# A change to a kernel

A Trainium2 kernel in raw Bass. Each change is traced through the code before it is run; then its result is given, and at the end why.

## The inputs

From the reference program:

~~~python
kernel_name = 'mk_sandwich_d2_jaxref_r8_2b9d07'
~~~

The reference program's inputs, by name, type and shape:

~~~text
L0_attn_x: float32 [2, 2048, 128]
L0_attn_W_qkv: float32 [384, 128]
L0_attn_b_qkv: float32 [384]
L0_ffn_router_w: float32 [8, 128]
L0_ffn_w_fc: float32 [8, 512, 128]
L0_ffn_w_proj: float32 [8, 128, 512]
L0_ffn_shared_fc: float32 [512, 128]
L0_ffn_shared_proj: float32 [128, 512]
L1_attn_W_q: float32 [128, 128]
L1_attn_b_q: float32 [128]
L1_attn_W_k: float32 [128, 128]
L1_attn_b_k: float32 [128]
L1_attn_W_v: float32 [128, 128]
L1_attn_b_v: float32 [128]
L1_attn_W_a: float32 [128, 128]
L1_attn_b_a: float32 [128]
L1_ffn_wqkv: float32 [2, 128, 1536]
L1_ffn_q_scale: float32 [2, 64]
L1_ffn_k_scale: float32 [2, 64]
L1_ffn_wo: float32 [2, 512, 128]
L1_ffn_ln_g: float32 [2, 128]
L1_ffn_ln_b: float32 [2, 128]
L1_ffn_w1: float32 [2, 128, 682]
L1_ffn_b1: float32 [2, 682]
L1_ffn_w2: float32 [2, 341, 128]
L1_ffn_b2: float32 [2, 128]
~~~

## The kernel

This version passes the check below. Parts that the changes do not touch are left out, as marked.

~~~python
from contextlib import ExitStack
import numpy as np
import concourse.bass as bass
from concourse import mybir
ALU = mybir.AluOpType
ACT = mybir.ActivationFunctionType
F32 = mybir.dt.float32
BF16 = mybir.dt.bfloat16
F32R = mybir.dt.float32r
AX = mybir.AxisListType.X
P = 128
B, N = 2, 2048
G = 512
NIT = N // G
NC = G // P
E, FF = 8, 512
NF = FF // P
NE = E + 1
H, DH, W = 8, 64, 64
INNER = H * DH
NM = INNER // P
DEPTH = 2
HID = 341
HC = [P, P, HID - 2 * P]
# ... lines 25 to 31 stand in the diff
    c["ident"] = np.eye(P, dtype=np.float32)
    c["mean_w"] = np.full((P, P), 1.0 / P, np.float32)
    c["center_w"] = (np.eye(P) - 1.0 / P).astype(np.float32)
    d = i[None, :] - i[:, None]
    c["decay"] = (np.where(d >= 0, ALPHA ** np.maximum(d, 0), 0.0) / np.sqrt(P)).astype(np.float32)
    c["qdecay"] = np.broadcast_to(ALPHA ** (i + 1.0) / np.sqrt(P), (P, P)).astype(np.float32)
# ... lines 38 to 44 stand in the diff
    before = np.where(k >= q, 0.0, NEG)
    rest = np.concatenate([np.concatenate([own, before], 1), np.concatenate([before, own], 1)], 0)
    first = rest.copy()
    first[:W, W:] = NEG
    c["band"] = np.stack([np.tile(first, (1, 4)), np.tile(rest, (1, 4))], 1).astype(np.float32)
    half = np.arange(0, DH, 2, dtype=np.float32)
    inv = (1.0 / np.float32(10000.0) ** (half / np.float32(DH))).astype(np.float32)
    t = np.arange(N, dtype=np.float32)
    fr = (t[:, None] * inv[None, :]).astype(np.float32)
    base = ((half + np.float32(0.4 * DH)) / np.float32(1.4 * DH)).astype(np.float32)
    power = ((t - N // 2) / np.float32(W // 2)).astype(np.float32)
# ... lines 56 to 60 left out
    c["rot"] = np.stack([lay(cos * sc, False), lay(sin * sc, True), lay(cos / sc, False), lay(sin / sc, True)], 1).astype(np.float32)
    return c
def sandwich_kernel(nc, a, out):
    with ExitStack() as ctx:
        def sb(name, shape, dt=F32):
            return ctx.enter_context(nc.sbuf_tensor(name, shape, dt))
        def sem(name):
            return ctx.enter_context(nc.semaphore(name))
        def sems(phase, names, streams=B):
            return {n: [nc.alloc_semaphore(f"{phase}_{n}_{b}") for b in range(streams)] for n in names.split()}
# ... lines 71 to 73 left out
        NS, PASSES = 2 * B, NIT // 2
        bank = [[ctx.enter_context(nc.psum_tensor(f"bank{b}{i}", [P, G], F32)) for i in range(4)] for b in range(B)]
        two = [(bank[t % B][t // B * 2], bank[t % B][t // B * 2 + 1]) for t in range(NS)]
# ... lines 77 to 82 left out
        cen = {w: sb(f"{w}_cen", [P, B, G]) for w in ("pre", "post")}
        sq = {w: sb(f"{w}_sq", [P, B, G]) for w in ("pre", "post")}
        xn = {w: sb(f"{w}_xn", [P, B, G]) for w in ("pre", "post")}
        sq4 = [sq[w][:, b, :] for w in sq for b in range(B)]
# ... lines 87 to 90 left out
        def group(it, t):
            return t % B, bass.ds((2 * it + t // B) * G, G)
        KEPT, INPUT = INNER + 2 * HID + 3 * P, 2 * 8 * P + INNER
        wl = sb("wl", [P, DEPTH, KEPT])
        wi_hi, wi_lo = (sb(name, [P, INPUT], F32R) for name in ("wi_hi", "wi_lo"))
        def scope():
            stack = ctx.enter_context(ExitStack())
            return stack, lambda name, shape, dt=F32: stack.enter_context(nc.sbuf_tensor(name, shape, dt))
# ... lines 99 to 105 left out
        def ln_names(pre):
            return " ".join(f"{pre}_{s}" for s in LN.split())
        def ln_pe_center(pe, S, pre, t, n, src, psum):
            pe.wait_ge(S[f"{pre}_in"][t], n)
            nc.tensor.matmul(psum[:, :], center_w[:, :], src, start=True, stop=True).then_inc(S[f"{pre}_cen"][t], 1)
        def ln_act_square(act, S, pre, t, n, psum, to):
            act.wait_ge(S[f"{pre}_cen"][t], n)
            nc.scalar.activation(to, psum[:, :], ACT.Square).then_inc(S[f"{pre}_sq"][t], 1)
        def ln_pe_var(pe, S, pre, t, n, psum, squares):
            pe.wait_ge(S[f"{pre}_sq"][t], n)
            nc.tensor.matmul(psum[:, :], mean_w[:, :], squares, start=True, stop=True).then_inc(S[f"{pre}_var"][t], 1)
        def ln_act_rstd(act, S, pre, t, n, psum, to):
            act.wait_ge(S[f"{pre}_var"][t], n)
            nc.scalar.activation(to, psum[:, :], ACT.Ln, bias=eps[:, :]).then_inc(S[f"{pre}_rstd"][t], 1)
            act.wait_ge(S[f"{pre}_rstd"][t], 2 * n - 1)
            nc.scalar.activation(to, to, ACT.Exp, scale=-0.5).then_inc(S[f"{pre}_rstd"][t], 1)
        def ln_dve_scale(dve, S, pre, t, n, dst, psum, rstd):
            dve.wait_ge(S[f"{pre}_rstd"][t], 2 * n)
# ... lines 124 to 130 stand in the diff
        s_moe = sem("s_moe")
        s_set = sem("s_set")
        s_layers = sem("s_layers")
        s_input = sem("s_input")
        s_rot = sem("s_rot")
        s_band = sem("s_band")
        vec = sb("vec", [P, DEPTH, 13])
        pair_ones = sb("pair_ones", [P, P])
        eps6 = sb("eps6", [P, 1])
        ten_ln2 = sb("ten_ln2", [P, 1])
        zero = sb("zero", [P, 1])
        causal = sb("causal", [P, P])
        w_g = sb("w_g", [P, 4 * P])
        b_g = sb("b_g", [P, 3])
        nb_gate = sb("nb_gate", [P, 1])
        b_v = sb("b_v", [P, P])
        experts_scope, sbe = scope()
        wfc = sbe("wfc", [P, NE * FF])
# ... lines 149 to 157 left out
        with nc.Block() as block:
            @block.sync
            def _(sp):
                def load_x(half):
                    for b in range(B):
                        cols = slice(half * N // 2, (half + 1) * N // 2)
                        sp.dma_start(x[:, b, cols], a["xT"][:, b * N:(b + 1) * N][:, cols]).then_inc(s_x, 16)
                load_x(0)
                for t, name in loads0:
                    sp.dma_start(t[:, :], a[name]).then_inc(s_loaded, 16)
                sp.dma_start(w_a[:, :], a["wqkvT"]).then_inc(s_loaded, 16)
# ... lines 169 to 184 left out
            def _(dve):
                nc.vector.memset(eps[:, :], 1e-5).then_inc(s_set, 1)
                nc.vector.memset(eps6[:, :], 1e-6).then_inc(s_set, 1)
                nc.vector.memset(zero[:, :], 0.0).then_inc(s_set, 1)
                nc.vector.memset(ten_ln2[:, :], float(10 * np.log(2.0))).then_inc(s_set, 1)
                dve.wait_ge(s_loaded, 16 * (len(loads0) + 3))
                nc.vector.tensor_copy(ident_bf[:, :], ident[:, :]).then_inc(s_set, 1)
        S = sems("lin", ln_names("pre") + " qkT qk qg kv kvb kw scores dstate probs o " + ln_names("post") + " done", NS)
# ... lines 193 to 196 left out
        kv = [kvs[:, t, :, :] for t in range(NS)]
# ... lines 198 to 201 left out
        with nc.Block() as block:
            @block.tensor
            def _(pe):
                with pe.Fori(0, PASSES) as it:
                    n = it + 1
                    for t in range(NS):
                        b, cols = group(it, t)
# ... lines 209 to 214 left out
                        nc.tensor.matmul(two[t][1][:, :], w_a[:, P:2 * P], xn4[t], start=True, stop=True).then_inc(S["qk"][t], 1)
# ... lines 216 to 248 left out
            def _(dve):
# ... lines 250 to 281 left out
            def _(act):
                nc.scalar.preload_act_table_set(LN_EXP)
                with act.Fori(0, PASSES) as it:
# ... lines 285 to 289 left out
                    for t in range(NS):
                        act.wait_ge(S["qk"][t], n)
                        nc.scalar.activation(qT[t], two[t][0][:, :], ACT.Identity, bias=b_qk[:, 0:1]).then_inc(S["qkT"][t], 1)
                        nc.scalar.activation(kT[t], two[t][1][:, :], ACT.Identity, bias=b_qk[:, 1:2]).then_inc(S["qkT"][t], 1)
                    for t in range(NS):
                        act.wait_ge(S["kvb"][t], 2 * n)
                        nc.scalar.activation(chunks(kw[t]), kv[t][:, :, 0:P], ACT.Copy, scale=kdecay[:, 0:1]).then_inc(S["kw"][t], 1)
# ... lines 297 to 299 left out
                    for t in range(NS):
                        ln_act_square(act, S, "post", t, n, two[t][0], sq4[t])
                    for t in range(NS):
                        ln_act_rstd(act, S, "post", t, n, two[t][1], sq4[t])
            @block.gpsimd
            def _(pool):
                for t in range(NS):
                    nc.gpsimd.sem_inc(S["pre_in"][t], 1)
                pool.wait_ge(s_x, 2 * 16 * B)
                for t in range(NS):
                    nc.gpsimd.sem_inc(S["pre_in"][t], PASSES - 1)
                with pool.Fori(0, PASSES) as it:
                    n = it + 1
                    for t in range(NS):
                        pool.wait_ge(S["qkT"][t], 2 * n)
                        nc.gpsimd.tensor_tensor(chunks(qg[t]), chunks(qT[t]), over_chunks(qdecay), ALU.mult).then_inc(S["qg"][t], 1)
                    for t in range(NS):
                        b, cols = group(it, t)
                        pool.wait_ge(S["post_out"][t], n)
# ... lines 319 to 333 stand in the diff
        HALVES = range(0, NF // 2), range(NF // 2, NF)
        PRE_CENTER, PRE_VAR = 4, 6
        def started(q):
            return not isinstance(q, int) or q > 0
        with nc.Block() as block:
            @block.tensor
            def _(pe):
                def hidden(b, q, k, chunks=range(NF)):
                    e = ORDER[k]
                    for j in chunks:
                        if started(q) or j >= 2:
                            pe.wait_ge(S["relu"][b], q * NF + j - 1)
                        product(bank[b][j % 2][:, :], w_hi[:, e * FF + j * P:e * FF + (j + 1) * P],
                                w_lo[:, e * FF + j * P:e * FF + (j + 1) * P], in_hi[:, b, :], in_lo[:, b, :]
                                ).then_inc(S["fc"][b], 1)
                def project(b, q, k, part=range(NC)):
                    if part[0] == 0:
                        if started(q):
                            pe.wait_ge(S["acc"][b], q)
                        pe.wait_ge(S["hid"][b], q * NF + NF)
# ... lines 354 to 357 left out
                    if part[-1] == NC - 1:
                        mm.then_inc(S["proj"][b], 1)
                def pre_center(b, g, first=False):
                    if not first:
                        pe.wait_ge(S["sub"][b], g)
                    nc.tensor.matmul(bank[b][3][:, :], center_w[:, :], x[:, b, tok(g)], start=True, stop=True
                                     ).then_inc(S["pre_cen"][b], 1)
# ... lines 365 to 369 left out
                def logits(b, n):
                    pe.wait_ge(S["done"][b], n)
                    for c in range(NC):
                        mm = nc.tensor.matmul(bank[b][3][:, c * E:(c + 1) * E], xn["pre"][:, b, c * P:(c + 1) * P],
                                              router[:, :], start=True, stop=True)
# ... lines 375 to 409 left out
                for b in range(B):
                    pe.wait_ge(S["in_lo"][b], 1)
                    pe.wait_ge(S["w_lo"][0], 1)
                    hidden(b, 0, 0)
                project(0, 0, 0)
                pe.wait_ge(S["w_lo"][0], NE)
                with pe.Fori(0, NIT - 1) as it:
                    n = it + 1
                    experts(it, True)
                    for b in range(B):
                        turn(b, it, it + 2)
                        if b == 0:
                            pe.wait_ge(S["in_lo"][0], n + 1)
# ... lines 423 to 425 left out
                    pe.wait_ge(S["in_lo"][1], n + 1)
# ... lines 427 to 430 left out
                experts(NIT - 1, False)
                for b in range(B):
                    turn(b, NIT - 1, NIT)
                for b in range(B):
                    post_center(b, NIT)
                for b in range(B):
# ... lines 437 to 473 stand in the diff
                def square(b, q, chunks=range(NF)):
                    for j in chunks:
                        dve.wait_ge(S["relu"][b], q * NF + j + 1)
                        if started(q) and j == 0:
                            dve.wait_ge(S["proj"][b], q)
                        nc.vector.tensor_tensor(hid[:, b, j, :], relu[:, b, j, :], relu[:, b, j, :], ALU.mult
                                                ).then_inc(S["hid"][b], 1)
# ... lines 481 to 483 left out
                def scale(w, b, n):
                    dve.wait_ge(S[f"{w}_rstd"][b], 2 * n)
                    nc.vector.tensor_tensor(xn[w][:, b, :], cen[w][:, b, :], sq[w][:, b, :], ALU.mult
                                            ).then_inc(S[f"{w}_out"][b], 1)
                def rest(b, n):
                    dve.wait_ge(S["in_hi"][b], n)
                    nc.vector.tensor_tensor(in_lo[:, b, :], xn["pre"][:, b, :], in_hi[:, b, :].bitcast(F32), ALU.subtract
                                            ).then_inc(S["in_lo"][b], 1)
                def start_sum(b, q, g):
                    dve.wait_ge(S["proj"][b], q + 1)
                    if started(q):
                        dve.wait_ge(S["accT"][b], g)
                        dve.wait_ge(S["acc"][b], q)
                    nc.vector.tensor_copy(acc[:, b, :, :], bank[b][2][:, :].rearrange("p (c d) -> p c d", c=NC)
                                          ).then_inc(S["acc"][b], 1)
                def combine(b, g, k):
                    q = g * NE + k
# ... lines 501 to 513 stand in the diff
                    for k in range(1, NE):
                        q = g * NE + k
                        square(0, q)
                        combine(1, g, k - 1)
                        square(1, q)
                        for b in range(B):
                            if more and k == PRE_CENTER + 1:
                                keep("pre", b, g + 2)
                            if more and k == NE - 1:
                                dve.wait_ge(S["fc"][b], (g + 1) * NE * NF)
# ... lines 524 to 538 left out
                with dve.Fori(0, NIT - 1) as it:
# ... lines 540 to 546 left out
                    for b in range(B):
                        dve.wait_ge(S["done"][b], n)
# ... lines 549 to 552 left out
                for b in range(B):
                    dve.wait_ge(S["done"][b], NIT)
                    scale("post", b, NIT)
            @block.scalar
            def _(act):
                nc.scalar.preload_act_table_set(LN_EXP)
                def rectify(b, q, chunks=range(NF)):
                    for j in chunks:
                        act.wait_ge(S["fc"][b], q * NF + j + 1)
                        if started(q):
                            act.wait_ge(S["hid"][b], q * NF + j - NF + 1)
                        nc.scalar.activation(relu[:, b, j, :], bank[b][j % 2][:, :], ACT.Relu).then_inc(S["relu"][b], 1)
                def centred_square(w, b, n):
                    act.wait_ge(S[f"{w}_cen"][b], n)
                    if w == "pre" and started(n - 1):
                        act.wait_ge(S["pre_out"][b], n - 1)
                    nc.scalar.activation(sq[w][:, b, :], bank[b][3][:, :], ACT.Square).then_inc(S[f"{w}_sq"][b], 1)
                def experts(g, more):
# ... lines 571 to 580 stand in the diff
                            if more and k == PRE_VAR + 1:
                                ln_act_rstd(act, S, "pre", b, g + 2, bank[b][3], sq["pre"][:, b, :])
                            if more and k == NE - 1:
                                high(b, g + 2)
                def high(b, n):
                    act.wait_ge(S["pre_out"][b], n)
                    nc.scalar.activation(in_hi[:, b, :], xn["pre"][:, b, :], ACT.Copy).then_inc(S["in_hi"][b], 1)
# ... lines 588 to 596 stand in the diff
                act.wait_ge(s_moe, 32)
                high_weights(0)
                for b in range(B):
                    centred_square("pre", b, 1)
                for b in range(B):
                    ln_act_rstd(act, S, "pre", b, 1, bank[b][3], sq["pre"][:, b, :])
                for b in range(B):
# ... lines 604 to 608 left out
                with act.Fori(0, NIT - 1) as it:
# ... lines 610 to 620 left out
                for b in range(B):
                    take(b, NIT)
                for b in range(B):
                    centred_square("post", b, NIT)
                for b in range(B):
                    ln_act_rstd(act, S, "post", b, NIT, bank[b][3], sq["post"][:, b, :])
            @block.gpsimd
            def _(pool):
                for b in range(B):
                    nc.gpsimd.sem_inc(S["done"][b], 1)
                for k in range(NE):
                    e = slice(ORDER[k] * FF, (ORDER[k] + 1) * FF)
                    pool.wait_ge(S["w_hi"][0], k + 1)
                    nc.gpsimd.tensor_tensor(w_lo[:, e], wfc[:, e], w_hi[:, e].bitcast(F32), ALU.subtract).then_inc(S["w_lo"][0], 1)
                with pool.Fori(0, NIT) as it:
                    for b in range(B):
                        pool.wait_ge(S["post_out"][b], it + 1)
# ... lines 638 to 644 stand in the diff
            @block.tensor
            def _(pe):
                with pe.Fori(0, PASSES) as it:
                    n = it + 1
                    for t in range(NS):
                        b, cols = group(it, t)
                        ln_pe_center(pe, S, "pre", t, n, x[:, b, cols], two[t][0])
                    for t in range(NS):
                        ln_pe_var(pe, S, "pre", t, n, two[t][1], sq4[t])
                    for t in range(NS):
                        pe.wait_ge(S["pre_out"][t], n)
# ... lines 656 to 659 left out
                        mm.then_inc(S["kv"][t], 1)
                    for t in range(NS):
                        pe.wait_ge(S["expd"][t], n)
                        nc.tensor.matmul(two[t][0][:, :], w_g[:, 0:P], xn4[t], start=True, stop=True)
                        pe.wait_ge(S["v"][t], n)
                        nc.tensor.matmul(two[t][1][:, :], w_g[:, P:2 * P], xn4[t], start=True, stop=True).then_inc(S["qk"][t], 1)
                    for t in range(NS):
                        pe.wait_ge(S["qv"][t], 2 * n)
            @block.vector
            def _(dve):
                with dve.Fori(0, PASSES) as it:
                    n = it + 1
                    for t in range(NS):
                        ln_dve_scale(dve, S, "pre", t, n, xn4[t], two[t][0], sq4[t])
                    for t in range(NS):
                        b, cols = group(it, t)
                        dve.wait_ge(S["kv"][t], n)
                        dve.wait_ge(S["expd"][t], n)
                        nc.vector.tensor_tensor(chunks(vs[:, b, cols]), chunks(two[t][1][:, :]), over_chunks(b_v), ALU.add
                                                ).then_inc(S["v"][t], 1)
                    for t in range(NS):
                        b, cols = group(it, t)
                        nc.vector.tensor_scalar(cen4[t], cen4[t], 1.0, None, ALU.add).then_inc(S["plus"][t], 1)
                        dve.wait_ge(S["plus"][t], n)
                        nc.vector.reciprocal(la[:, b, cols], cen4[t]).then_inc(S["A"][t], 1)
            @block.scalar
            def _(act):
                nc.scalar.preload_act_table_set(LN_EXP)
                with act.Fori(0, PASSES) as it:
                    n = it + 1
                    for t in range(NS):
                        ln_act_square(act, S, "pre", t, n, two[t][0], sq4[t])
                    for t in range(NS):
                        ln_act_rstd(act, S, "pre", t, n, two[t][1], sq4[t])
                    for t in range(NS):
                        act.wait_ge(S["kv"][t], n)
                        nc.scalar.activation(cen4[t], two[t][0][:, :], ACT.Exp, bias=nb_gate[:, 0:1], scale=-1.0).then_inc(S["expd"][t], 1)
                    for t in range(NS):
                        b, cols = group(it, t)
                        act.wait_ge(S["qk"][t], n)
                        nc.scalar.activation(qs_[:, b, cols], two[t][0][:, :], ACT.Relu, bias=b_g[:, 0:1]).then_inc(S["qv"][t], 1)
                        nc.scalar.activation(ks_[:, b, cols], two[t][1][:, :], ACT.Relu, bias=b_g[:, 1:2]).then_inc(S["qv"][t], 1)
                    for t in range(NS):
                        b, cols = group(it, t)
                        act.wait_ge(S["A"][t], n)
                        nc.scalar.activation(la[:, b, cols], la[:, b, cols], ACT.Ln, bias=eps6[:, :]).then_inc(S["la"][t], 1)
            @block.gpsimd
            def _(pool):
                for t in range(NS):
                    nc.gpsimd.sem_inc(S["pre_in"][t], PASSES)
        release(S)
        S = sems("gla", "eL wk v wkt wktok scores dstate probs nd plus rec init " + ln_names("post") + " done", NS)
# ... lines 712 to 717 left out
        with nc.Block() as block:
            @block.tensor
            def _(pe):
                pe.wait_ge(S["init"][1], 1)
                with pe.Fori(0, PASSES) as it:
                    n = it + 1
                    for t in range(NS):
                        b, first = t % B, (2 * it + t // B) * G
# ... lines 726 to 744 left out
                    for t in range(NS):
                        b, first = t % B, (2 * it + t // B) * G
# ... lines 747 to 762 left out
            def _(dve):
# ... lines 764 to 767 left out
                with dve.Fori(0, PASSES) as it:
                    n = it + 1
                    for t in range(NS):
                        b, cols = group(it, t)
# ... lines 772 to 796 left out
            def _(act):
                nc.scalar.preload_act_table_set(LN_EXP)
                for b in range(B):
                    act.wait_ge(S["sum"][b], 1)
                with act.Fori(0, PASSES) as it:
                    n = it + 1
                    for t in range(NS):
                        b, cols = group(it, t)
                        nc.scalar.activation(cen4[t], la[:, b, cols], ACT.Exp).then_inc(S["eL"][t], 1)
                    for t in range(NS):
                        act.wait_ge(S["wkt"][t], n)
                        nc.scalar.activation(wkt[t], two[t][0][:, :], ACT.Copy).then_inc(S["wktok"][t], 1)
                    for t in range(NS):
                        act.wait_ge(S["nd"][t], n)
                        act.wait_ge(S["done"][t], n)
                        nc.scalar.activation(xn4[t], two[t][1][:, :], ACT.Identity, bias=eps6[:, :]).then_inc(S["plus"][t], 1)
                    for t in range(NS):
                        ln_act_square(act, S, "post", t, n, two[t][0], sq4[t])
                    for t in range(NS):
                        ln_act_rstd(act, S, "post", t, n, two[t][1], sq4[t])
            @block.gpsimd
            def _(pool):
                for b in range(B):
                    nc.gpsimd.memset(st3[:, b, NSLOT - 1, :], 0.0).then_inc(S["init"][0], 1)
                nc.gpsimd.memset(ones[:, :], 1.0).then_inc(S["init"][1], 1)
                for t in range(NS):
                    nc.gpsimd.sem_inc(S["done"][t], 1)
                with pool.Fori(0, PASSES) as it:
                    for t in range(NS):
                        b, cols = group(it, t)
                        nc.gpsimd.tensor_copy(v3[t], vs[:, b, cols]).then_inc(S["v"][t], 1)
                    for t in range(NS):
                        b, cols = group(it, t)
                        pool.wait_ge(S["post_out"][t], it + 1)
                        nc.gpsimd.tensor_tensor(x[:, b, cols], x[:, b, cols], xn4[t], ALU.add).then_inc(S["done"][t], 1)
        release(S)
        gated_scope.close()
        LO, HI = slice(0, DH), slice(DH, P)
        y = [sb(f"stream{i}", [P, B, N + 1]) for i in range(2)]
        qr = sb("qr", [P, B, NM, G])
        kr = sb("kr", [P, B, NM, W + G])
        vt = sb("vt", [P, B, NC, INNER])
        vb = sb("vb", [P, B, NC + 1, INNER])
        y1 = sb("y1", [P, B, G + 1])
        rot = sb("rot", [P, 4, G])
        band = sb("band_bf", [P, NIT, G], BF16)
        prob = [cen["pre"], sq["pre"]]
# ... lines 844 to 846 left out
        u = [xn["pre"], xn["post"]]
        VALUE = [0, 3, 0]
        hn = cen["pre"]
        small = sb("small", [P, B, 4, H])
        queries = qr[:, :, :, :].rearrange("p b m g -> p (b m g)")
        raw, band_f32 = queries[:, 0:INPUT], queries[:, INPUT:INPUT + 2 * G]
# ... lines 853 to 911 stand in the diff
                at[0] += width
                return wl[:, l, at[0] - width:at[0]]
            w_o = part(INNER).rearrange("p (m w) -> p m w", m=NM)
            w_1 = part(2 * HID)
            w_2 = part(3 * P).rearrange("p (m w) -> p m w", m=3)
            PIECE = 4 * P
            PIECES = [0, 4, 1, 2, 3]
            def w_in(first, width):
                return wi_hi[:, first:first + width], wi_lo[:, first:first + width]
            VALUES_AT = {1: (0,), 3: (1,), 6: (2,), 7: (3,)}
            w_v = w_in(2 * 8 * P, INNER)
            S = sems(f"layer{l}", "w_hi w_lo nokeys go hs_hi hs_lo xy sqr nrm r rotd t3 qk halo v vcp sc0 sc1 mx0 mx1 ex0 ex1 rec0 rec1 pn0 pn1 pt0 pt1 ptc0 ptc1 pv oc wo y1 fold hn ag gl u w2 y2 "
                     + ln_names("mid"))
# ... lines 925 to 928 left out
            with nc.Block() as block:
                @block.sync
                def _(sp):
                    with sp.Fori(0, NIT) as it:
                        n = it + 1
                        for b in range(B):
                            sp.wait_ge(S["vcp"][b], NC * it + 1)
                            sp.dma_start(vb[HI, b, 0, :], vb[HI, b, NC, :]).then_inc(s_last[b], 16)
                        for h in range(2):
                            first, end = h * NC // 2, (h + 1) * NC // 2
                            for b in range(B):
                                sp.wait_ge(S["vcp"][b], NC * it + end)
                                sp.dma_start(vb[LO, b, first:end, :], vt[LO, b, first:end, :]).then_inc(s_vb[b][h], 16)
                                if h == 1:
                                    sp.wait_ge(s_last[b], 16 * n)
                                sp.dma_start(vb[HI, b, first + 1:end + 1, :], vt[HI, b, first:end, :]).then_inc(s_vb[b][h], 16)
                        for b in range(B):
                            sp.wait_ge(S["rotd"][b], 16 * n)
                        sp.dma_start(rot[:, :, :], a["rot"][:, :, bass.ds((n % NIT) * G, G)]).then_inc(s_rot, 16)
# ... lines 948 to 955 left out
                def _(pe):
                    def scores(b, p, c, band_of_chunk):
                        to = bank[b][p]
                        rows = slice(p * DH, (p + 1) * DH)
# ... lines 960 to 975 left out
                    def values(it, b, p, c):
                        pe.wait_ge(S[f"ptc{p}"][b], it * NC + c + 1)
                        rows = slice(p * DH, (p + 1) * DH)
# ... lines 979 to 1017 left out
                                nc.tensor.matmul(bank[b][2][:, :], pair_ones[:, :], sq["pre"][:, b, :], start=True, stop=True
                                                 ).then_inc(S["nrm"][b], 1)
# ... lines 1020 to 1076 left out
                def _(dve):
# ... lines 1078 to 1099 left out
                    with dve.Fori(0, NIT) as it:
# ... lines 1101 to 1108 left out
                                nc.vector.scalar_tensor_tensor(xn["pre"][:, b, :], bank[b][1][:, :], vec[:, l, s0 + 1:s0 + 2],
                                                               rot[:, t0 + 1, :], ALU.mult, ALU.mult).then_inc(S["rotd"][b], 1)
                                dve.wait_ge(S["sqr"][b], it * 8 + m + 1)
                                nc.vector.scalar_tensor_tensor(cen["pre"][:, b, :], bank[b][0][:, :], vec[:, l, s0:s0 + 1],
                                                               rot[:, t0, :], ALU.mult, ALU.mult).then_inc(S["rotd"][b], 1)
# ... lines 1114 to 1153 left out
                            nc.vector.scalar_tensor_tensor(hn[:, b, :], bank[b][0][:, :], vec[:, l, 4:5], sq["pre"][:, b, :],
                                                           ALU.mult, ALU.mult).then_inc(S["hn"][b], 1)
                        for j in range(3):
                            for b in range(B):
                                rows = slice(0, HC[j])
# ... lines 1159 to 1172 left out
                def _(act):
# ... lines 1174 to 1182 left out
                    with act.Fori(0, NIT) as it:
# ... lines 1184 to 1225 left out
                        for j in range(3):
                            for b in range(B):
                                rows = slice(0, HC[j])
# ... lines 1229 to 1235 left out
                def _(pool):
                    for b in range(B):
                        pool.wait_ge(S["nokeys"][b], 1)
                    with pool.Fori(0, NIT) as it:
                        n = it + 1
                        for b in range(B):
                            pool.wait_ge(S["xy"][b], it * 8 + 1)
                            nc.gpsimd.sem_inc(S["go"][b], 1)
                            nc.gpsimd.tensor_copy(kr[:, b, :, 0:W], kr[:, b, :, G:W + G]).then_inc(S["halo"][b], 1)
                        for m in range(8):
                            for b in range(B):
                                pool.wait_ge(S["rotd"][b], (it * 8 + m + 1) * 2)
                                nc.gpsimd.tensor_tensor(cen["pre"][:, b, :], cen["pre"][:, b, :], xn["pre"][:, b, :], ALU.add
                                                        ).then_inc(S["t3"][b], 1)
            release(S)
        S = sems("end", ln_names("post") + " half done", NS)
        yf = y[DEPTH % 2]
        s_out = sem("s_out")
        with nc.Block() as block:
            @block.sync
            def _(sp):
                for i in range(PASSES):
                    for t in range(NS):
                        first = (2 * i + t // B) * G
                        sp.wait_ge(S["done"][t], i + 2)
                        sp.dma_start(out[:, t % B * N + first:t % B * N + first + G], x[:, t % B, first:first + G]).then_inc(s_out, 16)
                sp.wait_ge(s_out, 16 * NS * PASSES)
            @block.tensor
            def _(pe):
                with pe.Fori(0, PASSES) as it:
                    n = it + 1
                    for t in range(NS):
                        ln_pe_center(pe, S, "post", t, n, cen4[t], two[t][0])
                    for t in range(NS):
                        ln_pe_var(pe, S, "post", t, n, two[t][1], sq4[t])
            @block.vector
            def _(dve):
                with dve.Fori(0, PASSES) as it:
                    n = it + 1
                    for t in range(NS):
                        ln_dve_scale(dve, S, "post", t, n, xn4[t], two[t][0], sq4[t])
            @block.scalar
            def _(act):
                with act.Fori(0, PASSES) as it:
                    n = it + 1
                    for t in range(NS):
                        b, first = t % B, (2 * it + t // B) * G
                        act.wait_ge(S["done"][t], n)
                        nc.scalar.activation(cen4[t][LO, :], yf[LO, b, bass.ds(first, G)], ACT.Copy).then_inc(S["half"][t], 1)
                        nc.scalar.activation(cen4[t][HI, :], yf[HI, b, bass.ds(first + 1, G)], ACT.Copy).then_inc(S["post_in"][t], 1)
                    for t in range(NS):
                        ln_act_square(act, S, "post", t, n, two[t][0], sq4[t])
                    for t in range(NS):
                        ln_act_rstd(act, S, "post", t, n, two[t][1], sq4[t])
            @block.gpsimd
            def _(pool):
                for t in range(NS):
                    nc.gpsimd.sem_inc(S["done"][t], 1)
                with pool.Fori(0, PASSES) as it:
                    for t in range(NS):
                        b, cols = group(it, t)
                        pool.wait_ge(S["post_out"][t], it + 1)
                        nc.gpsimd.tensor_tensor(x[:, b, cols], x[:, b, cols], xn4[t], ALU.add).then_inc(S["done"][t], 1)
def kernel(**inputs):
# ... lines 1300 to 1311 left out
    wl, wi = [], []
# ... lines 1313 to 1336 left out
    fc = np.concatenate([f["L0_ffn_w_fc"], f["L0_ffn_shared_fc"][None]], 0)
# ... lines 1338 to 1347 left out
~~~

## The check

Each version is built for the chip and then run in the instruction-level simulator with its race detector on. The run must end, and the outputs must be finite and agree with the reference within bounds. A version can fail by a data race, a semaphore race, a deadlock, NaN or inf, wrong values, a read of memory that it has not written, or a refusal by the build. The simulator fills memory that was never written with NaN and refuses most reads of bytes that still belong to an earlier tile. The race detector takes semaphore waits and drains, with what follows from them, as order. Queue order serves between TensorE's matmuls and transposes, except in the row-tile case below; on another engine it does not order a compute instruction's write after an earlier compute instruction's read, whatever the distance. It also counts as data races, when nothing orders them, two engines on one PSUM bank and 32-partition quadrant, reads included; two matmuls from different row tiles of one tiling mode into one bank and quadrant; and two Pool instructions in which different Q7 cores both read or both write the same 16 partitions, the cores being counted from each operand's start partition. A wait on an engine's compute instruction covers its earlier compute instructions. Most reads of SBUF or PSUM bytes last written under another tensor's name are refused, padding included.

## Change 1, to the kernel above

~~~diff
--- before.py
+++ after.py
@@ -25,7 +25,6 @@
 ALPHA = 0.99
 NEG = -1.0e30
 LN_EXP = "natural_log_exp_and_others"
-STAGES = 4
 def constants():
     i = np.arange(P)
     c = {}
@@ -38,7 +37,7 @@
     c["kdecay"] = (ALPHA ** (P - 1.0 - i)).astype(np.float32)[:, None]
     c["causal"] = (d >= 0).astype(np.float32)
     c["pair_ones"] = np.kron(np.eye(2), np.ones((DH, DH))).astype(np.float32)
-    c["rank"] = np.broadcast_to(E - np.arange(E, dtype=np.float32), (P, NC, E)).copy()
+    c["rank"] = np.broadcast_to(E - np.arange(E, dtype=np.float32), (P, B * NC, E)).copy()
     q = np.arange(W)[:, None]
     k = np.arange(W)[None, :]
     own = np.where(k <= q, 0.0, NEG)
@@ -124,7 +123,7 @@
             nc.vector.tensor_tensor(dst, psum[:, :], rstd, ALU.mult).then_inc(S[f"{pre}_out"][t], 1)
         b_qk = sb("b_qk", [P, 2])
         router = sb("router", [P, E])
-        rank = sb("rank", [P, NC, E])
+        rank = sb("rank", [P, B * NC, E])
         s_loaded = sem("s_loaded")
         s_later = sem("s_later")
         s_x = sem("s_x")
@@ -319,15 +318,15 @@
                         nc.gpsimd.tensor_tensor(x[:, b, cols], x[:, b, cols], xn4[t], ALU.add).then_inc(S["done"][t], 1)
         release(S)
         linear_scope.close()
-        S = sems("moe", "w_hi w_lo in_hi in_lo pre_cen pre_kept pre_sq pre_var pre_rstd pre_out logits sub expd comb route fc relu hid proj acc accT "
+        S = sems("moe", "w_hi w_lo in_hi in_lo pre_cen pre_kept pre_sq pre_var pre_rstd pre_out logits sub expd route fc relu hid proj acc accT "
                  "post_in post_cen post_kept post_sq post_var post_rstd post_out done")
-        ROUTE = 21
+        ROUTE = 22
         br = sbe("br", [P, B, G])
         relu = sbe("relu", [P, B, NF, G])
         hid = sbe("hid", [P, B, NF, G])
         acc = sbe("acc", [P, B, NC, P])
-        rt = sbe("rt", [P, B, 8, NC, E])
-        rs = sbe("rs", [P, B, 8, NC])
+        rt = sbe("rt", [P, 8, B * NC, E])
+        rs = sbe("rs", [P, 8, B * NC])
         w_hi, w_lo = (sbe(n, [P, NE * FF], F32R) for n in ("w_hi", "w_lo"))
         in_hi, in_lo = (sbe(n, [P, B, G], F32R) for n in ("in_hi", "in_lo"))
         ORDER = [E] + list(range(E))
@@ -437,37 +436,40 @@
                     var("post", b, NIT)
             @block.vector
             def _(dve):
-                def route(b, it):
+                def route(it):
                     done = [0]
                     def step(ins):
                         done[0] += 1
-                        ins.then_inc(S["route"][b], 1)
-                        dve.wait_ge(S["route"][b], it * ROUTE + done[0])
+                        ins.then_inc(S["route"][0], 1)
+                        dve.wait_ge(S["route"][0], it * ROUTE + done[0])
                     def spread(k):
-                        return rs[:, b, k, :][:, :, None].to_broadcast([P, NC, E])
+                        return rs[:, k, :][:, :, None].to_broadcast([P, B * NC, E])
                     def pick(prob, m, eq, t, k, hot):
-                        step(nc.vector.tensor_reduce(rs[:, b, m, :], rt[:, b, prob], AX, ALU.max))
-                        step(nc.vector.tensor_tensor(rt[:, b, eq], rt[:, b, prob], spread(m), ALU.is_equal))
-                        step(nc.vector.tensor_tensor(rt[:, b, t], rt[:, b, eq], rank[:, :, :], ALU.mult))
-                        step(nc.vector.tensor_reduce(rs[:, b, k, :], rt[:, b, t], AX, ALU.max))
-                        step(nc.vector.tensor_tensor(rt[:, b, hot], rt[:, b, t], spread(k), ALU.is_equal))
-                    logits = bank[b][3][:, 0:NC * E].rearrange("p (c e) -> p c e", c=NC)
-                    dve.wait_ge(S["logits"][b], it + 1)
-                    step(nc.vector.tensor_reduce(rs[:, b, 0, :], logits, AX, ALU.max))
-                    nc.vector.tensor_tensor(rt[:, b, 0], logits, spread(0), ALU.subtract).then_inc(S["sub"][b], 1)
-                    dve.wait_ge(S["expd"][b], it + 1)
-                    step(nc.vector.tensor_reduce(rs[:, b, 1, :], rt[:, b, 1], AX, ALU.add))
-                    step(nc.vector.reciprocal(rs[:, b, 2, :], rs[:, b, 1, :]))
-                    step(nc.vector.tensor_tensor(rt[:, b, 2], rt[:, b, 1], spread(2), ALU.mult))
+                        step(nc.vector.tensor_reduce(rs[:, m, :], rt[:, prob], AX, ALU.max))
+                        step(nc.vector.tensor_tensor(rt[:, eq], rt[:, prob], spread(m), ALU.is_equal))
+                        step(nc.vector.tensor_tensor(rt[:, t], rt[:, eq], rank[:, :, :], ALU.mult))
+                        step(nc.vector.tensor_reduce(rs[:, k, :], rt[:, t], AX, ALU.max))
+                        step(nc.vector.tensor_tensor(rt[:, hot], rt[:, t], spread(k), ALU.is_equal))
+                    for b in range(B):
+                        rows = slice(b * NC, (b + 1) * NC)
+                        logits = bank[b][3][:, 0:NC * E].rearrange("p (c e) -> p c e", c=NC)
+                        dve.wait_ge(S["logits"][b], it + 1)
+                        step(nc.vector.tensor_reduce(rs[:, 0, rows], logits, AX, ALU.max))
+                        nc.vector.tensor_tensor(rt[:, 0, rows], logits, rs[:, 0, rows][:, :, None].to_broadcast([P, NC, E]),
+                                                ALU.subtract).then_inc(S["sub"][b], 1)
+                    dve.wait_ge(S["expd"][0], it + 1)
+                    step(nc.vector.tensor_reduce(rs[:, 1, :], rt[:, 1], AX, ALU.add))
+                    step(nc.vector.reciprocal(rs[:, 2, :], rs[:, 1, :]))
+                    step(nc.vector.tensor_tensor(rt[:, 2], rt[:, 1], spread(2), ALU.mult))
                     pick(2, 3, 3, 3, 4, 4)
-                    step(nc.vector.scalar_tensor_tensor(rt[:, b, 5], rt[:, b, 4], -2.0, rt[:, b, 2], ALU.mult, ALU.add))
+                    step(nc.vector.scalar_tensor_tensor(rt[:, 5], rt[:, 4], -2.0, rt[:, 2], ALU.mult, ALU.add))
                     pick(5, 5, 6, 6, 6, 7)
-                    step(nc.vector.tensor_tensor(rs[:, b, 7, :], rs[:, b, 3, :], rs[:, b, 5, :], ALU.add))
-                    step(nc.vector.tensor_scalar(rs[:, b, 6, :], rs[:, b, 7, :], 1e-9, None, ALU.max))
-                    step(nc.vector.reciprocal(rs[:, b, 7, :], rs[:, b, 6, :]))
-                    step(nc.vector.tensor_tensor(rt[:, b, 3], rt[:, b, 4], rt[:, b, 7], ALU.add))
-                    step(nc.vector.tensor_tensor(rt[:, b, 5], rt[:, b, 3], rt[:, b, 2], ALU.mult))
-                    step(nc.vector.tensor_tensor(rt[:, b, 6], rt[:, b, 5], spread(7), ALU.mult))
+                    step(nc.vector.tensor_tensor(rs[:, 7, :], rs[:, 3, :], rs[:, 5, :], ALU.add))
+                    step(nc.vector.tensor_scalar(rs[:, 6, :], rs[:, 7, :], 1e-9, None, ALU.max))
+                    step(nc.vector.reciprocal(rs[:, 7, :], rs[:, 6, :]))
+                    step(nc.vector.tensor_tensor(rt[:, 3], rt[:, 4], rt[:, 7], ALU.add))
+                    step(nc.vector.tensor_tensor(rt[:, 5], rt[:, 3], rt[:, 2], ALU.mult))
+                    step(nc.vector.tensor_tensor(rt[:, 6], rt[:, 5], spread(7), ALU.mult))
                     assert done[0] == ROUTE, done[0]
                 dve.wait_ge(s_later, 16 * (len(loads1) + 2))
                 nc.vector.tensor_scalar(nb_gate[:, :], b_g[:, 2:3], -1.0, None, ALU.mult).then_inc(s_set, 1)
@@ -501,13 +503,13 @@
                     if k == 0:
                         start_sum(b, q, g)
                         return
-                    if k == 1:
-                        route(b, g)
+                    if k == 1 and b == 0:
+                        route(g)
                     dve.wait_ge(S["proj"][b], q + 1)
                     dve.wait_ge(S["acc"][b], q)
                     for c in range(NC):
                         ins = nc.vector.scalar_tensor_tensor(acc[:, b, c, :], bank[b][2][:, c * P:(c + 1) * P],
-                                                             rt[:, b, 6, c, ORDER[k]:ORDER[k] + 1], acc[:, b, c, :],
+                                                             rt[:, 6, b * NC + c, ORDER[k]:ORDER[k] + 1], acc[:, b, c, :],
                                                              ALU.mult, ALU.add)
                     ins.then_inc(S["acc"][b], 1)
                 def experts(g, more):
@@ -571,10 +573,8 @@
                     for k in range(1, NE):
                         for b in range(B):
                             rectify(b, g * NE + k)
-                            if k == 1 and b == 1:
-                                probabilities(0, g)
-                            if k == 2 and b == 0:
-                                probabilities(1, g)
+                        if k == 1:
+                            probabilities(g)
                         for b in range(B):
                             if more and k == PRE_CENTER + 1:
                                 centred_square("pre", b, g + 2)
@@ -588,9 +588,10 @@
                 def high_weights(k):
                     e = slice(ORDER[k] * FF, (ORDER[k] + 1) * FF)
                     nc.scalar.activation(w_hi[:, e], wfc[:, e], ACT.Copy).then_inc(S["w_hi"][0], 1)
-                def probabilities(b, g):
-                    act.wait_ge(S["sub"][b], g + 1)
-                    nc.scalar.activation(rt[:, b, 1], rt[:, b, 0], ACT.Exp).then_inc(S["expd"][b], 1)
+                def probabilities(g):
+                    for b in range(B):
+                        act.wait_ge(S["sub"][b], g + 1)
+                    nc.scalar.activation(rt[:, 1], rt[:, 0], ACT.Exp).then_inc(S["expd"][0], 1)
                 def take(b, n):
                     act.wait_ge(S["accT"][b], n)
                     nc.scalar.activation(br[:, b, :], bank[b][3][:, :], ACT.Copy).then_inc(S["post_in"][b], 1)
@@ -638,7 +639,7 @@
                         nc.gpsimd.tensor_tensor(x[:, b, tok(it)], x[:, b, tok(it)], xn["post"][:, b, :], ALU.add).then_inc(S["done"][b], 1)
         release(S)
         experts_scope.close()
-        S = sems("gate", ln_names("pre") + " qk kv qv expd plus A la v done", NS)
+        S = sems("gate", ln_names("pre") + " qk kv qv expd plus A la v", NS)
         gated_scope, sbg = scope()
         qs_, ks_, la, vs = (sbg(name, [P, B, N]) for name in ("qs", "ks", "la", "vs"))
         with nc.Block() as block:
@@ -853,59 +854,59 @@
         hs_hi, hs_lo = (sb(name, [P, B, G], F32R) for name in ("hs_hi", "hs_lo"))
         NU = 2 * B * NC
         S = sems("start", ln_names("pre"), NS)
-        if STAGES >= 4:
-            with nc.Block() as block:
-                @block.sync
-                def _(sp):
-                    sp.dma_start(band_f32, a["band"].rearrange("p k g -> p (k g)")).then_inc(s_band, 16)
-                    sp.dma_start(raw, a["wi"][0]).then_inc(s_input, 16)
-                    sp.dma_start(rot[:, :, :], a["rot"][:, :, 0:G]).then_inc(s_rot, 16)
-                @block.tensor
-                def _(pe):
-                    with pe.Fori(0, PASSES) as it:
-                        n = it + 1
-                        for t in range(NS):
-                            b, cols = group(it, t)
-                            ln_pe_center(pe, S, "pre", t, n, x[:, b, cols], two[t][0])
-                        for t in range(NS):
-                            ln_pe_var(pe, S, "pre", t, n, two[t][1], sq4[t])
-                        for t in range(NS):
-                            pe.wait_ge(S["pre_out"][t], 2 * n)
-                @block.vector
-                def _(dve):
-                    dve.wait_ge(s_band, 16)
-                    nc.vector.tensor_copy(band[:, 0, :], band_f32[:, 0:G]).then_inc(s_set, 1)
-                    for k in range(1, NIT):
-                        nc.vector.tensor_copy(band[:, k, :], band_f32[:, G:2 * G]).then_inc(s_set, 1)
-                    for b in range(B):
-                        for l in range(2):
-                            nc.vector.memset(y[l][:, b, 0:1], 0.0).then_inc(s_set, 1)
-                        nc.vector.memset(vb[:, b, NC, :], 0.0).then_inc(s_set, 1)
-                    dve.wait_ge(s_set, 6 + NIT + 3 * B)
-                    with dve.Fori(0, PASSES) as it:
-                        n = it + 1
-                        for t in range(NS):
-                            b, first = t % B, (2 * it + t // B) * G
-                            dve.wait_ge(S["pre_rstd"][t], 2 * n)
-                            nc.vector.tensor_tensor(y[0][LO, b, bass.ds(first, G)], two[t][0][LO, :], sq4[t][LO, :], ALU.mult
-                                                    ).then_inc(S["pre_out"][t], 1)
-                            nc.vector.tensor_tensor(y[0][HI, b, bass.ds(first + 1, G)], two[t][0][HI, :], sq4[t][HI, :], ALU.mult
-                                                    ).then_inc(S["pre_out"][t], 1)
-                @block.scalar
-                def _(act):
-                    nc.scalar.preload_act_table_set(LN_EXP)
-                    with act.Fori(0, PASSES) as it:
-                        n = it + 1
-                        for t in range(NS):
-                            ln_act_square(act, S, "pre", t, n, two[t][0], sq4[t])
-                        for t in range(NS):
-                            ln_act_rstd(act, S, "pre", t, n, two[t][1], sq4[t])
-                @block.gpsimd
-                def _(pool):
-                    for t in range(NS):
-                        nc.gpsimd.sem_inc(S["pre_in"][t], PASSES)
+        with nc.Block() as block:
+            @block.sync
+            def _(sp):
+                sp.dma_start(band_f32, a["band"].rearrange("p k g -> p (k g)")).then_inc(s_band, 16)
+                sp.dma_start(raw, a["wi"][0]).then_inc(s_input, 16)
+                sp.dma_start(rot[:, :, :], a["rot"][:, :, 0:G]).then_inc(s_rot, 16)
+            @block.tensor
+            def _(pe):
+                with pe.Fori(0, PASSES) as it:
+                    n = it + 1
+                    for t in range(NS):
+                        b, cols = group(it, t)
+                        ln_pe_center(pe, S, "pre", t, n, x[:, b, cols], two[t][0])
+                    for t in range(NS):
+                        ln_pe_var(pe, S, "pre", t, n, two[t][1], sq4[t])
+                    for t in range(NS):
+                        pe.wait_ge(S["pre_out"][t], 2 * n)
+            @block.vector
+            def _(dve):
+                for b in range(B):
+                    for l in range(2):
+                        nc.vector.memset(y[l][:, b, 0:1], 0.0).then_inc(s_set, 1)
+                    nc.vector.memset(vb[:, b, NC, :], 0.0).then_inc(s_set, 1)
+                dve.wait_ge(s_set, 6 + 3 * B)
+                with dve.Fori(0, PASSES) as it:
+                    n = it + 1
+                    for t in range(NS):
+                        b, first = t % B, (2 * it + t // B) * G
+                        dve.wait_ge(S["pre_rstd"][t], 2 * n)
+                        nc.vector.tensor_tensor(y[0][LO, b, bass.ds(first, G)], two[t][0][LO, :], sq4[t][LO, :], ALU.mult
+                                                ).then_inc(S["pre_out"][t], 1)
+                        nc.vector.tensor_tensor(y[0][HI, b, bass.ds(first + 1, G)], two[t][0][HI, :], sq4[t][HI, :], ALU.mult
+                                                ).then_inc(S["pre_out"][t], 1)
+                dve.wait_ge(s_band, 16)
+                nc.vector.tensor_copy(band[:, 0, :], band_f32[:, 0:G]).then_inc(s_set, 1)
+                for k in range(1, NIT):
+                    nc.vector.tensor_copy(band[:, k, :], band_f32[:, G:2 * G]).then_inc(s_set, 1)
+                dve.wait_ge(s_set, 6 + NIT + 3 * B)
+            @block.scalar
+            def _(act):
+                nc.scalar.preload_act_table_set(LN_EXP)
+                with act.Fori(0, PASSES) as it:
+                    n = it + 1
+                    for t in range(NS):
+                        ln_act_square(act, S, "pre", t, n, two[t][0], sq4[t])
+                    for t in range(NS):
+                        ln_act_rstd(act, S, "pre", t, n, two[t][1], sq4[t])
+            @block.gpsimd
+            def _(pool):
+                for t in range(NS):
+                    nc.gpsimd.sem_inc(S["pre_in"][t], PASSES)
         release(S)
-        for l in range(DEPTH if STAGES >= 4 else 0):
+        for l in range(DEPTH):
             yin, yout = y[l % 2], y[(l + 1) % 2]
             at = [0]
             def part(width, l=l, at=at):
~~~

### Trace

1. Hunks in order.
- `STAGES` goes.
- Host `rank` and SBUF `rank` become `[P, 8, 8]` (B*NC = 8).
- The moe semaphore list loses `comb`, and `ROUTE` goes 21 to 22.
- `rt` and `rs` become `[P, 8, 8, 8]` and `[P, 8, 8]`, with the stream folded into the chunk axis.
- `route(it)` handles both streams. It uses `route[0]`, `expd[0]`, `sub[b]`, `logits[b]` and `bank[b][3]`.
- `combine` calls it only for `k == 1 and b == 0` and reads `rt[:, 6, b*NC+c, ...]`.
- ACT `probabilities(g)` runs once after both rectifies of k = 1.
- The gate list loses `done`.
- The start block is dedented, and the band copies move behind the DVE loop with a split `s_set` wait.

2. Does the step count match the constant? Two logit maxima (one per b) make 2. Sum, reciprocal and product bring it to 5. `pick` gives 10, the `-2.0` step 11, the second `pick` 16, and the last six 22. `ROUTE = 22` and the assert hold. The two subtracts carry `sub[b]` and are not counted. For g = 0 the waits run 1..22, for g = 1 23..44, and for g = 3 67..88. Only DVE increments `route[0]`, each increment followed by its wait, so no other increment can meet it.

3. Shapes. `rt[:, prob]` is `[P,8,8]`, reduced over X into `rs[:, m, :]`, `[P,8]`. `spread(k)` is `[P,8,8]` and `rank[:, :, :]` matches. The logits view is `[P,4,8]` against `rt[:, 0, rows]` and the broadcast of `rs[:, 0, rows]`; rows are 0:4 and 4:8. The subtract has one PSUM input and one SBUF input, which the Trainium skill allows: at most one tensor input from PSUM per VectorE instruction. `combine` takes a `[P,1]` scalar; `ORDER[k]` for k = 1..8 is 0..7, inside E = 8, and `b*NC+c` reaches 7.

4. Who fills `rank` before its read? SBUF and host array change together. If it is loaded by the generic form `t[:, :]`, that slices a 3-D tensor whole. The load list is left out; DVE starts with `dve.wait_ge(s_later, 16 * (len(loads1) + 2))`, and the diff does not move this. Growth is 128 bytes per partition, and `rt` and `rs` keep their size.

5. Read-after-write inside `route`. The subtract for b reads `rs[:, 0, rows]` after the step that waited for its maximum. ACT reads all of `rt[:, 0]` after `for b in range(B): act.wait_ge(S["sub"][b], g + 1)`, so both halves are written. DVE reads `rt[:, 1]` after `dve.wait_ge(S["expd"][0], it + 1)`. Only one Exp per group increments `expd[0]`, so values 1..4 are reached one by one. Every later producer is a `step`.

6. Write-after-read across groups. Could `rt[:, 6]` be overwritten while stream 1 still reads the previous group's gates? It is first written by the second `pick`. `combine(1, g-1, 8)` ends with `acc[1]`. Before `route(g)` DVE has executed `start_sum(0, g*9, g)` and `combine(1, g, 0)`, each with `dve.wait_ge(S["acc"][b], q)`, at 9 for g = 1 and 27 for g = 3. That covers both streams' last readers. `rt[:, 0]` for g+1 is rewritten after DVE saw `expd[0]` = g+1, so ACT's read is finished. `rt[:, 1]` is rewritten by ACT after `sub` = g+2, which DVE issues after the stepped reads of group g.

7. PSUM bank 3. After stream b's logits, PE overwrites the bank in `pre_center` after `pe.wait_ge(S["sub"][b], g)`. The increment is still on the subtract, the last logits reader, so the reuse is ordered for both streams. Streams use separate banks.

8. Can the merged route deadlock? The printed DVE order for k = 1 is `square(0,q)`, `combine(1,g,0)`, `square(1,q)`. The call `combine(0,g,1)` is in unprinted lines, and the interleaving puts it after those. ACT runs `rectify(0,1)`, `rectify(1,1)`, then `probabilities`. `square(1,q)` needs relu of stream 1, which ACT issues before it blocks on `sub[1]`. DVE then enters `route`, posts both subtracts and waits for `expd[0]`, which ACT now delivers. No cycle between those two.

9. What does PE need? `route` now waits for `logits[1]` earlier than before. If `logits(1, ·)` stood behind `hidden(0, ·, 2)`, PE would wait for relu of k = 2, which ACT issues only after `probabilities`, and that would be a cycle. If both logits stand no later than k = 1's work, PE reaches them: `project(0, ·, 1)` needs only `acc[0]` at q = 1, from `start_sum`. The call site of `logits` is left out. Its own wait, `done[1]` at n, depends on Pool finishing the previous group's post. For n = 1 Pool supplies it at once by `sem_inc`; for later n Pool follows `post_out`. The printed lines show no cycle, so this remains open.

10. Gates in use. `combine(1, g, 1)` runs at k = 2 after `route` has completed all 22 steps, so it reads finished gates. On the last group (g = 3, `more` false) ACT still reaches `if k == 1: probabilities(g)`, which does not depend on `more`.

11. Removed names. No printed line uses `comb`, and the printed gate block has no `S["done"]`. `STAGES` appears only in the two places edited.

12. Start block. Earlier `s_set` increments are five at setup plus `nb_gate`, making 6. The six memsets give 12, and `dve.wait_ge(s_set, 6 + 3 * B)` is 12. This orders the memset of `y[0][:, b, 0:1]` before the loop writes `y[0][LO, b, 0]`. The four band copies raise it to 16, and the final wait is 6+4+6 = 16, the old total.

13. Could the band copies now read bytes already replaced? `band_f32` and `raw` are disjoint columns of `qr`. The loop writes only `y[0]`, and ACT and PE touch `sq4`, `two` and `x`. The layer that writes `qr` and reads `band` comes in a later block, after the closing wait on 16. `s_band` ≥ 16 still precedes the first copy, so the move is harmless.

14. Weighing. Counts, shapes and both directions of reuse close. The riskiest new access is the shared overwrite of `rt[:, 6]`, closed by `dve.wait_ge(S["acc"][b], q)` in `start_sum` for both streams. The remaining risk is a deadlock through the unprinted position of stream 1's logits on PE. The forecast is that the version passes.

Verdict before the run: it passes the check (chance of passing: 82 in 100).

### Result

The version passed the check.

## Why change 1 passed

A near version failed with a data race:

~~~text
RaceCondition: Single-core race (core 0)
WRITE(stream0) without proper synchronization with prior op WRITE(stream0) which is DVE instruction #885, but this WRITE is only synchronized with DVE instructions through #884.
Prior Instruction I-4687 : DVE Memset out=[dt.float32@stream0_set:[[4098, 128], [1, 1]]] mode=Const constant=0  update:S[s_set]++1
Current Instruction I-4703 : DVE TensorTensor out=[dt.float32@stream0_set:R[DVE_tmp_4710][[4098, 64], [1, 512]]] in=[dt.float32@bank00_set:[[512, 64], [1, 512]], dt.float32@pre_sq_set:[[1024, 64], [1, 512]]] op=AluOpType.mult  update:S[start_pre_out_0]++1
~~~

From that version to this one:

~~~diff
--- before.py
+++ after.py
@@ -878,4 +878,5 @@
                         nc.vector.memset(y[l][:, b, 0:1], 0.0).then_inc(s_set, 1)
                     nc.vector.memset(vb[:, b, NC, :], 0.0).then_inc(s_set, 1)
+                dve.wait_ge(s_set, 6 + 3 * B)
                 with dve.Fori(0, PASSES) as it:
                     n = it + 1
~~~

One easy place to break was the moved band setup in the start block. In the kernel before the change `dve.wait_ge(s_set, 6 + NIT + 3 * B)`, 16, stood before the DVE loop and also covered the memsets. The change moves the band copies and that wait behind the loop.

The loop's first store, `y[0][LO, b, bass.ds(first, G)]` with `first` = 0, then rewrites column 0 of partitions 0 to 63. `nc.vector.memset(y[l][:, b, 0:1], 0.0)` has just written those bytes. The added `dve.wait_ge(s_set, 6 + 3 * B)` keeps it right: 6 earlier increments plus six memsets give 12.

The near version differs only by lacking that line. Its message names I-4687, a Memset of one column of `stream0_set` on 128 partitions, and I-4703, a TensorTensor on 64 partitions reading `bank00_set`. Both are DVE writes; the later is "only synchronized with DVE instructions through #884", and the memset is #885. Offsets are not printed, but `bank00_set` and `start_pre_out_0` mark t = 0, so stream 0's column 0 is the overlap.

The message supplies the deciding rule: the checker takes no write-after-write order from DVE's queue. The Trainium skill ("VectorE: DVE Perf Modes") measures missing order between two Vector instructions only for read-after-write. Chip harm from this pair was not run.

The trace in hindsight. The forecast was right. Step 12 decided it: 6 + 6 = 12 before the loop, 12 + 4 = 16 after the copies, and it named the very pair that the near version's message reports.

Two steps are false. Step 11 says "`STAGES` appears only in the two places edited". The diff removes three: the definition, `if STAGES >= 4:` and `range(DEPTH if STAGES >= 4 else 0)`. Step 9 says that `project(0, ·, 1)` "needs only `acc[0]`", but `project` also has `pe.wait_ge(S["hid"][b], q * NF + NF)`. That wait is met by `square(0, q)`, which DVE issues before `route`, so the slip adds no cycle.

Steps 4, 8 and 9 rested on left-out lines: the load of `rank`, the call of `combine(0,g,1)` and the place of `logits` on PE. The pass settles these for the simulator: `rank` was loaded and no cycle arose.

To carry over. When a change moves setup copies and their semaphore wait behind a loop, list the other writes that the wait covered. A memset of bytes that the loop's first store rewrites on the same Vector engine still needs a wait that covers it, or an explicit drain, before that store.
